# A change to a kernel

A Trainium2 kernel in Tile. Each change is traced through the code before it is run; then its result is given, and at the end why.

## The inputs

The reference program's inputs, by name, type and shape:

~~~text
x: float32 [1, 48, 48, 768]
L0_conv_qkv_w: float32 [768, 2304]
L0_conv_qkv_b: float32 [2304]
L0_conv_proj_w: float32 [768, 768]
L0_conv_proj_b: float32 [768]
L0_conv_rel_pos_h: float32 [95, 64]
L0_conv_rel_pos_w: float32 [95, 64]
L0_conv_ln1_g: float32 [768]
L0_conv_ln1_b: float32 [768]
L0_conv_ln2_g: float32 [768]
L0_conv_ln2_b: float32 [768]
L0_conv_mlp_w1: float32 [768, 3072]
L0_conv_mlp_b1: float32 [3072]
L0_conv_mlp_w2: float32 [3072, 768]
L0_conv_mlp_b2: float32 [768]
L1_conv_w1: float32 [2, 8, 96, 96]
L1_conv_b1: float32 [2, 8, 96]
L1_conv_w2: float32 [2, 8, 96, 96]
L1_conv_b2: float32 [2, 8, 96]
~~~

## The kernel

This version passes the check below. Parts that the changes do not touch are left out, as marked.

~~~python
from contextlib import ExitStack
from functools import partial
import concourse.bass as bass
import concourse.tile as tile
from concourse import mybir
from concourse.bass import ds, ts
from concourse._compat import with_exitstack
F32 = mybir.dt.float32
F32R = mybir.dt.float32r
I32 = mybir.dt.int32
AF = mybir.ActivationFunctionType
ALU = mybir.AluOpType
AX = mybir.AxisListType
PSUM = bass.MemoryType.PSUM
DRAM = bass.MemoryType.DRAM
P = 128
HW = 48
T = HW * HW
NT = T // P
C = 768
NC = C // P
HD = 64
SG = 768
FF = 4 * C
FCH = 256
TB = 768
G = 384
NB = 8
BS = C // NB
CH = C // 2
KW = HW // 2 + 1
LAM = 0.01
LOW = -3.0e38
BIG = 1.0e15
V_LN1G, V_LN1B, V_LN2G, V_LN2B, V_QB, V_KB, V_VB, V_B1 = 0, 6, 12, 18, 24, 30, 36, 42
V_N = V_B1 + FF // P
# ... lines 37 to 62 left out
):
    nc = tc.nc
    def balanced_copy(i, dst, src):
        if i % 2:
            nc.scalar.copy(dst, src)
        else:
            nc.vector.tensor_copy(dst, src)
    const = ctx.enter_context(tc.tile_pool(name="const", bufs=1))
    ident = const.tile([P, P], F32, name="ident")
    nc.sync.dma_start(out=ident, in_=c_ident)
    vec = const.tile([P, V_N], F32, name="vec")
    nc.sync.dma_start(out=vec, in_=vecs)
    eps = const.tile([P, 1], F32, name="eps")
    nc.vector.memset(eps, 1e-5)
    ones = const.tile([P, P], F32, name="ones")
    nc.vector.memset(ones, 1.0)
    def col(i):
        return vec[:, i : i + 1]
    dram = ctx.enter_context(tc.tile_pool(name="scratch", bufs=1, space=DRAM))
    z1 = [dram.tile([HW * 2 * KW, CH], F32, name=f"z1_{k}") for k in range(2)]
    z2 = [dram.tile([HW * 2 * KW, CH], F32, name=f"z2_{k}") for k in range(2)]
    q_d = [dram.tile([P, T], F32, name=f"q_d{i}") for i in range(NC)]
    k_d = [dram.tile([P, T], F32, name=f"k_d{i}") for i in range(NC)]
    v_d = dram.tile([T, C], F32, name="v_d")
    oT = dram.tile([C, T], F32, name="oT")
    big1 = ctx.enter_context(tc.tile_pool(name="big1", bufs=1))
    main = big1.tile([P, NT * C], F32, name="main")
    x1 = main.rearrange("p (t c) -> p t c", t=NT)
    shared = big1.tile([P, NC * TB + 9 * G], F32, name="shared")
    xt = shared[:, : NC * TB].rearrange("p (c t) -> p c t", c=NC)
    xs = shared[:, NC * TB :].rearrange("p (k c t) -> p k c t", k=3, c=3)
    def normalise(pool, src, hat=None):
        stats = pool.tile([P, 2, 6], F32, name="stats")
        for i in range(2):
            nc.vector.bn_stats(stats[:, i, :], src[:, ts(i, C // 2)])
        mv = pool.tile([P, 2], F32, name="mv")
        nc.vector.bn_aggr(mv, stats.rearrange("p a b -> p (a b)"))
        rstd = pool.tile([P, 1], F32, name="rstd")
        nc.scalar.activation(rstd, mv[:, 1:2], AF.Sqrt, bias=eps)
        nc.vector.reciprocal(rstd, rstd)
        if hat is None:
            hat = pool.tile([P, C], F32, name="hat", bufs=4)
        nc.vector.tensor_scalar(hat, src, mv[:, 0:1], rstd, ALU.subtract, ALU.mult)
        return hat
    def transposed(psum, hats, dst, g, gcol, bcol, tag):
        for c in range(NC):
            tp = psum.tile([P, G], F32, name="tp", tag=tag)
# ... lines 110 to 119 left out
    def left(eng, a11, a12, a21, a22, s):
        eng.tensor_tensor(s[0], a21, a22, ALU.add)
        eng.tensor_tensor(s[1], s[0], a11, ALU.subtract)
        eng.tensor_tensor(s[2], a12, s[1], ALU.subtract)
        eng.tensor_tensor(a21, a11, a21, ALU.subtract)
    def right(eng, b11, b12, b21, b22, t):
        eng.tensor_tensor(t[0], b12, b11, ALU.subtract)
        eng.tensor_tensor(t[1], b22, t[0], ALU.subtract)
        eng.tensor_tensor(t[2], b21, t[1], ALU.subtract)
        eng.tensor_tensor(b12, b22, b12, ALU.subtract)
    def sums_of_tokens(xt, xs):
        lo, hi = xt[:, 0:3], xt[:, 3:6]
        right(
            nc.vector, lo[:, :, :G], lo[:, :, G:], hi[:, :, :G], hi[:, :, G:],
            [xs[:, i] for i in range(3)],
        )
    def parts_of_tokens(xt, xs, at=slice(None)):
        blocks = [xt[:, ds(3 * i, 3), ts(j, G)] for i, j in ((0, 0), (1, 0), (0, 1), (1, 1))]
        return [a[:, :, at] for a in (*blocks, *(xs[:, i] for i in range(3)))]
    blocks = x.rearrange("(a h b w) c -> a b h w c", h=8, b=3, w=16)
    def by_rows(a):
        return a.rearrange("p (h b w) -> p b h w", h=8, b=3, w=16)
    def by_blocks(a):
        return a.rearrange("p (b h w) -> p b h w", h=8, b=3, w=16)
    with ExitStack() as flag_scope:
        flag_pool = flag_scope.enter_context(tc.tile_pool(name="flag", bufs=1))
        sums = flag_pool.tile([P, NC * (T // G)], F32, name="sums")
        inverse = flag_pool.tile([P, G], F32, name="inverse")
        nc.vector.memset(inverse, 0.0)
        col_parts = flag_pool.tile([P, 2 * T], F32, name="col_parts")
        col_hi, col_lo = (col_parts[:, ts(i, T)].bitcast(F32R) for i in range(2))
        pw = col_parts.rearrange("p (c f) -> p c f", c=NC)
        with ExitStack() as att:
            cst = att.enter_context(tc.tile_pool(name="att_const", bufs=1))
            relT = cst.tile([P, 2, 2, 112], F32, name="relT")
            select = cst.tile([P, 2, P], F32R, name="select")
            r_pool = att.enter_context(tc.tile_pool(name="att_r", bufs=2))
            b_pool = att.enter_context(tc.tile_pool(name="att_b", bufs=3))
            banks = {}
            def small_bank(name):
                return banks["small"].tile([P, G], F32, name=name, tag="small")
            copies = [0]
            def two_parts(hi, lo, src):
                both = shared[:, ds(3 * T + (copies[0] % 2) * G, G)]
                copies[0] += 1
                dims = {f"x{i}": k for i, k in enumerate(src.shape[1:])}
                names = " ".join(dims)
                both = both.rearrange(f"p ({names}) -> p {names}", **dims)
                nc.scalar.copy(both, src)
                nc.scalar.copy(hi, src)
                nc.vector.tensor_tensor(lo, both, hi.bitcast(F32), ALU.subtract)
            heads = {}
            def fetch_values(pr):
                nc.sync.dma_start(
                    out=heads[pr][2], in_=v_d[:, ts(pr, P)].rearrange("(k p) f -> p k f", p=P)
                )
            def fetch(pr, pool=None):
                if pool is None:
                    three = [shared[:, ts(i, T)] for i in range(3)]
                else:
                    three = [pool.tile([P, T], F32, name=name) for name in ("qT", "kT", "v")]
                qT, kT, v = three
                nc.sync.dma_start(out=qT, in_=q_d[pr])
                nc.sync.dma_start(out=kT, in_=k_d[pr])
                heads[pr] = qT, kT, v.rearrange("p (k f) -> p k f", k=NT)
            def columns(pr, i):
                qT = heads[pr][0].rearrange("p (c b h w) -> p b w c h", c=6, b=3, h=8)
                ps = small_bank("wp").rearrange("p (w c h) -> p w c h", w=8, h=8)
                for r in range(8):
                    w = 8 * i + r
                    for j in range(2):
                        nc.tensor.matmul(
                            ps[ts(j, 64), r], relT[:, j, 1, 47 - w : 111 - w],
                            qT[:, w // 16, w % 16], start=True, stop=True,
                        )
                hi, lo = (
                    a.rearrange("p (c b h w) -> p b w c h", c=6, b=3, h=8)[
                        :, i // 2, ds(8 * (i % 2), 8)
                    ]
                    for a in (col_hi, col_lo)
                )
                two_parts(hi, lo, ps)
            ready = {}
            def relative(pr, c):
                qT = heads[pr][0][:, ts(c, G)].rearrange("p (b h w) -> p h b w", b=3, h=8)
                hp = small_bank("hp")
                ps = hp.rearrange("p (b h w) -> p h b w", b=3, h=8)
                for r in range(8):
                    h = 8 * c + r
                    for j in range(2):
                        nc.tensor.matmul(
                            ps[ts(j, 64), r], relT[:, j, 0, 47 - h : 111 - h], qT[:, r],
                            start=True, stop=True,
                        )
                row_hi = r_pool.tile([P, G], F32R, name="row_hi")
                row_lo = r_pool.tile([P, G], F32R, name="row_lo")
                two_parts(row_hi, row_lo, hp)
                terms = b_pool.tile([P, 3, 3, G], F32R, name="terms")
                ready[pr, c] = terms
                for j in range(2):
                    for n, (row, column) in enumerate(((row_hi, col_hi), (row_lo, col_lo))):
                        for i in range(3):
                            rows = ds(64 * j + 16 * i, 16)
                            nc.sync.dma_start(
                                out=terms[ds(64 * j + 16 * n, 16), i].bitcast(F32),
                                in_=row[rows].bitcast(F32).unsqueeze(1).to_broadcast([16, 3, G]),
                            )
                            nc.sync.dma_start(
                                out=terms[ds(64 * j + 32 + 16 * n, 16), :, i].bitcast(F32),
                                in_=column[rows, ts(c, G)].bitcast(F32)
                                .unsqueeze(1).to_broadcast([16, 3, G]),
                            )
            def constants():
                nc.vector.memset(relT, 0.0)
                for j in range(2):
                    nc.sync.dma_start(out=relT[ts(j, 64), j], in_=rel)
                nc.vector.tensor_scalar(relT, relT, HD**0.5, None, ALU.mult)
                raw = shared[:, ds(3 * T + 2 * G, 2 * P)].rearrange("p (a k) -> p a k", a=2)
                for j in range(2):
                    nc.sync.dma_start(out=raw[ts(j, 64)], in_=c_select)
                nc.vector.tensor_copy(select, raw)
            def queries_keys_values(qkv):
                size = 0
                def view(*shape):
                    nonlocal size
                    n = 1
                    for k in shape:
                        n *= k
                    size += n
                    a = main[:, ds(size - n, n)]
                    if len(shape) == 2:
                        return a.rearrange("p (a b) -> p a b", b=shape[1])
                    return a.rearrange("p (a b c) -> p a b c", b=shape[1], c=shape[2])
                xt, xs = view(NC, TB), view(3, 3, G)
                pairs = [(view(NC, 2, P), view(3, 3, P)) for _ in range(2)]
                wpool = qkv.enter_context(tc.tile_pool(name="qkv_w", bufs=1))
                stage = qkv.enter_context(tc.tile_pool(name="qkv_out", bufs=7))
                upool = qkv.enter_context(tc.tile_pool(name="qkv_u", bufs=2))
                ln1 = qkv.enter_context(tc.tile_pool(name="ln1", bufs=3))
                psum = qkv.enter_context(tc.tile_pool(name="ps_qkv", bufs=1, space=PSUM))
                banks["small"] = qkv.enter_context(tc.tile_pool(name="ps_q", bufs=2, space=PSUM))
                wv = wpool.tile([P, NC, C], F32, name="wv")
                wvs = wpool.tile([P, 3, 3, CH], F32, name="wvs")
                def weights_of_values():
                    nc.sync.dma_start(
                        out=wv, in_=qkv_w[:, ds(2 * C, C)].rearrange("(c p) f -> p c f", p=P)
                    )
                    left(
                        nc.gpsimd, wv[:, 0:3, :CH], wv[:, 3:6, :CH], wv[:, 0:3, CH:], wv[:, 3:6, CH:],
                        [wvs[:, i] for i in range(3)],
                    )
                def weights_of(pr, slot):
                    w, ws = pairs[slot]
                    for i in range(2):
                        nc.sync.dma_start(
                            out=w[:, :, i],
                            in_=qkv_w[:, ds(i * C + pr * P, P)].rearrange("(c p) f -> p c f", p=P),
                        )
                    left(
                        nc.gpsimd, w[:, 0:3, 0], w[:, 3:6, 0], w[:, 0:3, 1], w[:, 3:6, 1],
                        [ws[:, i] for i in range(3)],
                    )
                    return w, ws
                arrived = {}
                def arrive(g):
                    x3 = b_pool.tile([P, 3, C], F32, name="x3", tag="terms")
                    for i in range(3):
                        nc.sync.dma_start(out=x3[:, i], in_=blocks[g, i])
                        normalise(ln1, x3[:, i], x3[:, i])
                    arrived[g] = x3
                def channels_first(g):
                    x3 = arrived[g]
                    for c0 in range(0, NC, 2):
                        tp = [psum.tile([P, G], F32, name=f"m{c0 % 4 + j}") for j in range(2)]
# ... lines 294 to 306 left out
                def seven(product):
                    bank = [psum.tile([P, G], F32, name=f"m{i}") for i in range(4)]
                    def made(i, k, first):
                        product(bank[i], k, first)
                        return bank[i]
                    m1 = upool.tile([P, G], F32, name="m1")
                    nc.scalar.copy(m1, made(0, 1, True))
                    u = upool.tile([P, G], F32, name="u")
                    nc.vector.tensor_tensor(u, made(1, 6, True), m1, ALU.add)
                    u7 = upool.tile([P, G], F32, name="u7")
# ... lines 317 to 321 left out
                def queries_and_keys(p, pr, slot):
                    w, ws = weights_of(pr, slot)
                    b11, b21, t3, b22, t1, t2, t4 = parts_of_tokens(xt, xs)
                    a11, a12, s3, a22 = (w[:, ds(3 * j, 3), i] for i in range(2) for j in range(2))
                    s1, s2, s4 = (ws[:, i] for i in range(3))
                    pairs_of = {
                        1: (a11, b11), 2: (a12, b21), 3: (s4, b22), 4: (a22, t4),
                        5: (s1, t1), 6: (s2, t2), 7: (s3, t3),
                    }
                    def product(bank, k, first):
                        a, b = pairs_of[k]
                        for c in range(3):
                            nc.tensor.matmul(
                                bank, a[:, c, :], b[:, c, :], start=(first and c == 0),
                                stop=(c == 2), skip_group_check=not first,
                            )
                    for i, j, bank, other in seven(product):
                        bias = col((V_QB, V_KB)[i - 1] + pr)
                        o = stage.tile([P, G], F32, name="o")
                        if other is None:
                            nc.scalar.activation(o, bank, AF.Identity, bias=bias)
                        else:
                            nc.vector.scalar_tensor_tensor(o, bank, bias, other, ALU.add, ALU.add)
                        nc.sync.dma_start(
                            out=(q_d, k_d)[i - 1][pr][:, ds(p * TB + (j - 1) * G, G)], in_=o
                        )
                def values(p, i):
                    b11, b21, t3, b22, t1, t2, t4 = parts_of_tokens(xt, xs, ts(i, P))
                    a11, a12, s3, a22 = (
                        wv[:, ds(3 * j, 3), ts(k, CH)] for k in range(2) for j in range(2)
                    )
                    s1, s2, s4 = (wvs[:, k] for k in range(3))
# ... lines 354 to 356 left out
                    }
                    def product(bank, k, first):
                        a, b = pairs_of[k]
                        for c in range(3):
                            nc.tensor.matmul(
                                bank, a[:, c, :], b[:, c, :], start=(first and c == 0),
                                stop=(c == 2), skip_group_check=not first,
                            )
                    for k, j, bank, other in seven(product):
                        o = stage.tile([P, G], F32, name="o")
                        if other is None:
                            nc.scalar.copy(o, bank)
                        else:
                            nc.vector.tensor_tensor(o, bank, other, ALU.add)
                        t = 6 * p + 3 * (j - 1) + i
                        nc.sync.dma_start(out=v_d[ts(t, P), ts(k - 1, CH)], in_=o)
# ... lines 373 to 390 left out
                                weights_of_values()
                            queries_and_keys(p, i, slot % 2)
                            slot += 1
                        if n == 1 and p < 2:
                            for g in (2 * p + 2, 2 * p + 3):
                                arrive(g)
                        if p == 2 and n == 0:
                            fetch(0)
                        elif p == 2 and n in (2, 3, 4):
                            for j in (0, 1):
                                columns(0, 2 * (n - 2) + j)
                        elif p == 2 and n in (5, 6, 7):
                            relative(0, n - 5)
                            if n == 6:
                                fetch_values(0)
            with tc.manual_schedule(engines={mybir.EngineType.PE}):
                with ExitStack() as qkv:
                    queries_keys_values(qkv)
                psum = att.enter_context(tc.tile_pool(name="ps_att", bufs=1, space=PSUM))
                banks["small"] = psum
                kv_b = att.enter_context(tc.tile_pool(name="att_kv_b", bufs=1))
                o_pool = att.enter_context(tc.tile_pool(name="att_o", bufs=2))
                kv = [None, kv_b]
                exps = main.rearrange("p (n j q) -> p n j q", n=18, j=2)
                RUN = 9
                def scores(pr, c, kt, p):
                    qT, kT = heads[pr][:2]
                    a, b = divmod(kt, 3)
                    sp = psum.tile([P, 2, 512], F32, name="sp", bufs=3)
                    for j in range(2):
                        at = slice(64 * j, 64 * j + 64)
                        nc.tensor.matmul(
                            sp[:, j, :G], kT[at, ts(kt, P)], qT[at, ts(c, G)],
                            start=True, stop=False,
                        )
                    for j in range(2):
                        at = slice(64 * j, 64 * j + 64)
                        nc.tensor.matmul(
                            sp[:, j, :G], select[at, a % 2], ready[pr, c][at, a // 2, b],
                            start=False, stop=True,
                        )
                    nc.scalar.activation(p, sp[:, :, :G], AF.Exp, scale=HD**-0.5)
                def products(op, v, kt0, ps, first):
                    for i in range(first, first + 3):
                        for j in range(2):
                            nc.tensor.matmul(
                                op[ts(j, 64)], v[:, kt0 + i, ts(j, 64)], ps[i][:, j, :],
                                start=(kt0 + i == 0), stop=(kt0 + i == NT - 1),
                            )
                def set_aside(op):
                    ot = o_pool.tile([P, G], F32, name="ot")
                    nc.scalar.copy(ot, op)
                    return ot
                def finish(pr, c, acc, ot):
                    den = small_bank("den")
                    for j in range(2):
                        nc.tensor.matmul(
                            den[ts(j, 64)], ones[:, 0:64], acc[:, j, :], start=True, stop=True
                        )
                    at = pr * (T // G) + c
                    rden = o_pool.tile([P, G], F32, name="rden", bufs=1)
                    nc.scalar.activation(
                        rden, den, AF.Identity, accum_out=sums[:, at : at + 1]
                    )
                    nc.vector.scalar_tensor_tensor(
                        ot, rden, col(V_VB + pr), ot, ALU.mult, ALU.add
                    )
                    nc.vector.reciprocal(rden, rden)
                    o = o_pool.tile([P, G], F32, name="o")
                    nc.vector.tensor_tensor(by_rows(o), by_blocks(ot), by_blocks(rden), ALU.mult)
                    nc.gpsimd.tensor_tensor(inverse, inverse, rden, ALU.add)
                    nc.sync.dma_start(out=oT[ts(pr, P), ts(c, G)], in_=o)
                runs = [(pr, c, u) for pr in range(NC) for c in range(T // G) for u in range(2)]
                waiting = done = op = acc = None
                for n, (pr, c, u) in enumerate(runs):
# ... lines 466 to 471 left out
                    if u == 0:
                        acc = o_pool.tile([P, 2, G], F32, name="acc")
                    made = []
                    for i in range(RUN):
# ... lines 476 to 478 left out
                        if kt:
                            nc.vector.tensor_tensor(acc, made[0] if kt == 1 else acc, p, ALU.add)
                        made.append(p)
                    small = []
                    if u and c < 3:
                        small.append(partial(relative, pr, c + 3))
                    if pr < NC - 1:
                        if (c, u) in ((3, 1), (4, 0), (4, 1)):
                            i = 2 * (2 * (c - 3) + u - 1)
                            small += [partial(columns, pr + 1, i), partial(columns, pr + 1, i + 1)]
                        if (c, u) == (5, 0):
                            small += [partial(relative, pr + 1, 0), partial(relative, pr + 1, 1)]
                        if (c, u) == (5, 1):
                            small.append(partial(relative, pr + 1, 2))
                    if u and done:
                        small.insert(1, partial(finish, *done))
                    for i in range(3):
                        if waiting and i:
                            products(*waiting, 3 * (i - 1))
                        if i < len(small):
                            small[i]()
                    if waiting:
                        products(*waiting, 6)
                        if u == 0:
                            done = (*runs[n - 1][:2], done_acc, set_aside(waiting[0]))
                    if u == 0:
                        op = psum.tile([P, G], F32, name="op")
# ... lines 506 to 511 left out
        ln2 = flag_scope.enter_context(tc.tile_pool(name="ln2", bufs=4))
        for i in range(4):
            ln2.tile([P, C], F32, name="hat")
        pj = flag_scope.enter_context(tc.tile_pool(name="proj", bufs=6))
        def residual(t):
            nc.sync.dma_start(out=x1[:, t, :], in_=x[ts(t, P), :])
            nc.gpsimd.tensor_tensor(x1[:, t, :], x1[:, t, :], pb, ALU.add)
        def outputs(t, og=None):
            if og is None:
                og = pj.tile([P, NC, P], F32, name="og")
            nc.sync.dma_start(out=og, in_=oT[:, ts(t, P)].rearrange("(c p) t -> p c t", p=P))
            return og
        def projected(psum, t, og):
            for k in range(2):
                pp = psum.tile([P, CH], F32, name="pp", tag="o")
                for c in range(NC):
                    nc.tensor.matmul(
                        pp, og[:, c, :], pw[:, c, ts(k, CH)], start=(c == 0), stop=(c == NC - 1)
                    )
                half = x1[:, t, ts(k, CH)]
                nc.vector.tensor_tensor(half, pp, half, ALU.add)
        EARLY = NT // 2
        with tc.tile_pool(name="ps_flag", bufs=1, space=PSUM) as psum, tc.tile_pool(
            name="ps_early", bufs=2, space=PSUM
        ) as psum_early, tc.manual_schedule(engines={mybir.EngineType.PE}):
            early = {t: outputs(t) for t in range(3)}
            pb = pj.tile([P, C], F32, name="pb", bufs=1)
            nc.sync.dma_start(out=pb, in_=proj_b[0, :].partition_broadcast(P))
            b2 = pj.tile([P, C], F32, name="b2_early", bufs=1)
# ... lines 541 to 543 left out
            total = flag_pool.tile([P, 2], F32, name="total")
            nc.vector.tensor_reduce(total[:, 0:1], sums, AX.X, ALU.add)
            nc.vector.tensor_reduce(total[:, 1:2], inverse, AX.X, ALU.add)
            within = flag_pool.tile([P, 2], F32, name="within")
            nc.vector.tensor_scalar(within, total, BIG, None, ALU.is_lt)
            both = flag_pool.tile([P, 1], F32, name="both")
            nc.vector.tensor_tensor(both, within[:, 0:1], within[:, 1:2], ALU.mult)
            for t in range(1, EARLY):
                if t == 2:
                    line = psum.tile([1, P], F32, name="line")
                    nc.tensor.transpose(line, both, ident)
                    all_f = flag_pool.tile([1, 1], F32, name="all_f")
                    nc.vector.tensor_reduce(all_f, line, AX.X, ALU.min)
                    all_i = flag_pool.tile([1, 1], I32, name="all_i")
# ... lines 558 to 564 left out
        with tc.If(safe < 1):
            with ExitStack() as att:
                xnT = main.rearrange("p (c t) -> p c t", c=NC)
                with tc.tile_pool(name="g_ln1", bufs=3) as ln1, tc.tile_pool(
                    name="g_ps_ln1", bufs=2, space=PSUM
                ) as psum:
                    for g in range(T // G):
                        hats = []
                        for i in range(3):
                            xi = ln1.tile([P, C], F32, name="g_xt")
                            nc.sync.dma_start(out=xi, in_=x[ts(3 * g + i, P), :])
                            hats.append(normalise(ln1, xi))
                        transposed(psum, hats, xnT, g, V_LN1G, V_LN1B, tag="m")
                psum = att.enter_context(tc.tile_pool(name="ps_gen", bufs=2, space=PSUM))
                cst = att.enter_context(tc.tile_pool(name="gen_const", bufs=1))
                w_pool = att.enter_context(tc.tile_pool(name="gen_w", bufs=1))
                q_pool = att.enter_context(tc.tile_pool(name="gen_q", bufs=1))
                p_pool = att.enter_context(tc.tile_pool(name="gen_p", bufs=2))
                s_pool = att.enter_context(tc.tile_pool(name="gen_s", bufs=2))
                relT = cst.tile([HD, 2, 112], F32, name="g_relT")
                nc.sync.dma_start(out=relT, in_=rel)
                kb = cst.tile([P, NC], F32, name="g_kb")
                nc.vector.tensor_scalar(kb, vec[:, V_KB : V_KB + NC], HD**-0.5, None, ALU.mult)
# ... lines 588 to 590 left out
                for pr in range(NC):
                    w3 = []
                    for n, name in enumerate(("g_wq", "g_wk", "g_wv")):
                        w = w_pool.tile([P, NC, P], F32, name=name)
                        nc.sync.dma_start(
                            out=w,
                            in_=qkv_w[:, ds(n * C + pr * P, P)].rearrange("(c p) f -> p c f", p=P),
                        )
                        w3.append(w)
                    wq, wk, wv = w3
                    vb = w_pool.tile([P, P], F32, name="g_vb")
                    nc.sync.dma_start(out=vb, in_=v_b[0, ts(pr, P)].partition_broadcast(P))
                    for g in range(T // G):
                        kp = psum.tile([P, G], F32, name="g_kp", tag="m")
# ... lines 605 to 615 left out
                        )
                    v = shared[:, ds(2 * T, T)].rearrange("p (k f) -> p k f", k=NT)
                    for g in range(T // G):
                        vp = psum.tile([P, 3, P], F32, name="g_vp", tag="m")
# ... lines 620 to 628 left out
                    for sg in range(T // SG):
                        q_aug = [
                            q_pool.tile([112, SG], F32, name=f"q_aug{j}", tag=f"q_aug{j}", bufs=2)
                            for j in range(2)
                        ]
                        for i in range(2):
                            qp = psum.tile([P, G], F32, name="qp", tag="m")
                            for c in range(NC):
                                nc.tensor.matmul(
                                    qp, wq[:, c, :], xnT[:, c, ds(sg * SG + i * G, G)],
                                    start=(c == 0), stop=(c == NC - 1),
                                )
# ... lines 641 to 648 left out
                        for i in range(2):
                            hp = psum.tile([P, G], F32, name="g_hp", tag="m")
                            for r in range(8):
                                h = sg * 16 + i * 8 + r
                                for j in range(2):
                                    nc.tensor.matmul(
                                        hp[ts(j, 64), ts(r, HW)],
                                        relT[:, 0, 47 - h : 111 - h],
                                        q_aug[j][0:64, ds((i * 8 + r) * HW, HW)],
                                        start=True, stop=True,
                                    )
                            nc.scalar.copy(q_aug[0][64:112, ts(i, G)], hp[0:48, :])
                            nc.vector.tensor_copy(q_aug[1][64:112, ts(i, G)], hp[64:112, :])
                        rwT = q_pool.tile([P, SG], F32, name="rwT")
                        q_by_w = [q.rearrange("p (h w) -> p w h", w=HW) for q in q_aug]
                        rwT_by_w = rwT.rearrange("p (h w) -> p w h", w=HW)
                        for i in range(2):
                            wp = psum.tile([P, 24, 16], F32, name="g_wp", tag="m")
                            for r in range(24):
                                w = i * 24 + r
                                for j in range(2):
                                    nc.tensor.matmul(
                                        wp[ts(j, 64), r, :],
                                        relT[:, 1, 47 - w : 111 - w],
                                        q_by_w[j][0:64, w, :],
                                        start=True, stop=True,
                                    )
                            balanced_copy(i, rwT_by_w[:, ts(i, 24), :], wp)
                        rw = q_pool.tile([P, SG // P, P], F32, name="rw")
                        for i in range(2):
                            rp = psum.tile([P, 3, P], F32, name="g_rp", tag="m")
# ... lines 680 to 682 left out
                        for j in range(2):
                            for qt in range(SG // P):
                                s = p_pool.tile([P, T], F32, name="s")
                                mx = s_pool.tile([P, T // G], F32, name="mx")
                                by_col = (
                                    rw[:, qt, ds(64 * j, HW)].unsqueeze(1).to_broadcast([P, 8, HW])
                                )
                                for g in range(T // G):
                                    sp = psum.tile([P, G], F32, name="g_sp", tag="s")
# ... lines 692 to 700 left out
                                nmx = s_pool.tile([P, 1], F32, name="nmx")
                                nc.vector.tensor_reduce(nmx, mx, AX.X, ALU.max, negate=True)
                                den = s_pool.tile([P, 1], F32, name="g_den")
                                nc.scalar.activation(s, s, AF.Exp, bias=nmx, accum_out=den)
                                rden = s_pool.tile([P, 1], F32, name="rden")
                                nc.vector.reciprocal(rden, den)
                                diag = s_pool.tile([P, P], F32, name="diag")
                                nc.gpsimd.tensor_scalar(diag, ident, rden, None, ALU.mult)
                                op = psum.tile([P, P], F32, name="g_op", tag="o")
                                for kg in range(NT // 3):
                                    tp = psum.tile([P, 3, P], F32, name="tpp", tag="t")
                                    for i in range(3):
                                        nc.tensor.transpose(tp[:, i, :], s[:, ts(3 * kg + i, P)], ident)
                                    pT = s_pool.tile([P, 3, P], F32, name="pT", bufs=4)
# ... lines 715 to 721 left out
                                bp = psum.tile([P, P], F32, name="bp", tag="m")
                                nc.tensor.matmul(bp, ones, diag, start=True, stop=True)
                                rows = slice(64 * j, 64 * j + 64)
                                bc = s_pool.tile([P, P], F32, name="bc")
                                nc.scalar.copy(bc[rows, :], bp[rows, :])
                                ot = s_pool.tile([P, P], F32, name="ot_g")
                                nc.vector.tensor_tensor(ot[rows, :], op[rows, :], bc[rows, :], ALU.mult)
                                nc.sync.dma_start(
                                    out=oT[ds(pr * P + 64 * j, 64), ds(sg * SG + qt * P, P)],
                                    in_=ot[rows, :],
                                )
            with tc.tile_pool(name="g_ps_proj", bufs=2, space=PSUM) as psum:
# ... lines 734 to 739 left out
        with tc.tile_pool(name="ps_proj", bufs=2, space=PSUM) as psum:
            hats = []
            for t in range(EARLY, NT):
                projected(psum, t, later[t] if t in later else outputs(t))
                n = t - EARLY
                if n < 6:
                    hats.append(normalise(ln2, x1[:, n, :]))
                    nc.gpsimd.tensor_tensor(x1[:, n, :], x1[:, n, :], b2, ALU.add)
                if n in (2, 5):
# ... lines 749 to 752 left out
    with ExitStack() as mlp:
        bias = mlp.enter_context(tc.tile_pool(name="mlp_const", bufs=1))
        b2 = bias.tile([P, C], F32, name="b2")
        nc.sync.dma_start(out=b2, in_=mlp_b2[0, :].partition_broadcast(P))
        rows_dft = bias.tile([P, 6, 2 * 2 * KW], F32, name="rows_dft")
        nc.sync.dma_start(out=rows_dft, in_=c_rows)
        psum = mlp.enter_context(tc.tile_pool(name="ps_mlp", bufs=1, space=PSUM))
        hpool = mlp.enter_context(tc.tile_pool(name="mlp_h", bufs=2))
        upool = mlp.enter_context(tc.tile_pool(name="mlp_u", bufs=2))
        wpool = mlp.enter_context(tc.tile_pool(name="mlp_w", bufs=2))
        n_f = FF // FCH
        kept = {}
        def hidden(p, n):
            w = wpool.tile([P, NC, FCH], F32, name="w1")
# ... lines 767 to 769 left out
            ws = wpool.tile([P, 3, 3, P], F32, name="w1s")
            a11, a12, a21, a22 = (w[:, ds(3 * j, 3), ts(i, P)] for i in range(2) for j in range(2))
            left(nc.gpsimd, a11, a12, a21, a22, [ws[:, i] for i in range(3)])
            v = wpool.tile([P, 2, C], F32, name="w2")
# ... lines 774 to 776 left out
            vs = wpool.tile([P, 3, CH], F32, name="w2s")
# ... lines 778 to 781 left out
            h = hpool.tile([P, 2, TB], F32, name="hT")
            hs = hpool.tile([P, 3, G], F32, name="hs", bufs=1)
            kept[p, n] = h, hs, v, vs
            bank = [psum.tile([P, G], F32, name=f"h{i}") for i in range(4)]
            def product(i, a, b, start):
                for c in range(3):
                    nc.tensor.matmul(
                        bank[i], a[:, c, :], b[:, c, :],
                        start=(start and c == 0), stop=(c == 2), skip_group_check=not start,
                    )
            def gelu(i, k, src):
                nc.scalar.activation(
                    h[:, i, ts(k, G)], src, AF.Gelu, bias=col(V_B1 + 2 * n + i)
                )
            def summed(src, other, name, bufs=2):
                t = upool.tile([P, G], F32, name=name, bufs=bufs)
                nc.vector.tensor_tensor(t, src, other, ALU.add)
                return t
            b11, b21, t3, b22, t1, t2, t4 = parts_of_tokens(xt, xs)
            s1, s2, s4 = (ws[:, i] for i in range(3))
            product(0, a11, b11, True)
            m1 = upool.tile([P, G], F32, name="m1")
            nc.scalar.copy(m1, bank[0])
            product(1, s2, t2, True)
            u = summed(bank[1], m1, "u")
            yield
            product(2, a21, t3, True)
            u7 = summed(bank[2], u, "u7")
            product(3, s1, t1, True)
            gelu(1, 1, summed(bank[3], u7, "c", 3))
            yield
            product(0, a12, b21, False)
            gelu(0, 0, bank[0])
            product(2, a22, t4, False)
            gelu(1, 0, summed(bank[2], u, "c", 3))
            product(3, s4, b22, False)
            gelu(0, 1, summed(bank[3], u, "c", 3))
            left(
                nc.vector, h[:, 0, :G], h[:, 1, :G], h[:, 0, G:], h[:, 1, G:],
# ... lines 821 to 824 left out
        def added(p, n, i):
            h, hs, v, vs = kept[p, n]
            bank = [psum.tile([P, CH], F32, name=f"o{k}") for k in range(4)]
            if n == 0:
                acc[i] = upool.tile([P, CH], F32, name=f"acc{i}", bufs=1)
            a11, a12, s3, a22 = (
                h[:, f, ds(k * G + i * P, P)] for f, k in ((0, 0), (1, 0), (0, 1), (1, 1))
            )
            s1, s2, s4 = (hs[:, k, ts(i, P)] for k in range(3))
# ... lines 834 to 839 left out
            def product(k, a, b, start, *into):
                nc.tensor.matmul(bank[k], a, b, start=start, stop=True, skip_group_check=not start)
                for dst in into:
                    nc.vector.tensor_tensor(dst, bank[k], dst, ALU.add)
            nc.tensor.matmul(bank[0], a11, b11, start=True, stop=True)
            if n == 0:
                nc.vector.tensor_copy(acc[i], bank[0])
            else:
                nc.vector.tensor_tensor(acc[i], bank[0], acc[i], ALU.add)
            product(1, s2, t2, True, acc[i])
            product(2, s3, t3, True, x22)
# ... lines 851 to 858 left out
        def rows_forward(p):
            for k in range(2):
                for g in (2 * p, 2 * p + 1):
                    for a, parts in enumerate(((0,), (1, 2), (3, 4), (5,))):
                        zp = psum.tile([2 * 2 * KW, CH], F32, name="zp", tag=f"o{a}")
# ... lines 864 to 868 left out
                        zt = upool.tile([2 * 2 * KW, CH], F32, name="zt", bufs=4)
# ... lines 870 to 872 left out
        def normalised(p, i):
            t = 6 * p + i
            hats[i] = hpool.tile([P, C], F32, name="hat2", bufs=6)
            normalise(upool, x1[:, t, :], hats[i])
            nc.gpsimd.tensor_tensor(x1[:, t, :], x1[:, t, :], b2, ALU.add)
        def turned():
            for j in range(2):
                for c in range(NC):
                    tp = psum.tile([P, G], F32, name="tp2", tag=f"h{c % 4}")
# ... lines 882 to 908 left out
    with ExitStack() as sp:
        psum = sp.enter_context(tc.tile_pool(name="ps_spec", bufs=2, space=PSUM))
        cst = sp.enter_context(tc.tile_pool(name="spec_const", bufs=1))
        zin = sp.enter_context(tc.tile_pool(name="spec_in", bufs=2))
        mid = sp.enter_context(tc.tile_pool(name="spec_mid", bufs=2))
        size = 0
        def view(rows, *shape):
            nonlocal size
            n = 1
            for k in shape:
                n *= k
            size += n
            names = "abc"[: len(shape)]
            dims = dict(zip(names, shape))
            return shared[:rows, ds(size - n, n)].rearrange(
                f"p ({' '.join(names)}) -> p {' '.join(names)}", **dims
            )
# ... lines 926 to 933 left out
        d1 = cst.tile([BS, 2, NB], F32, name="d1")
# ... lines 935 to 948 left out
        NBH = NB // 2
        class Unit:
            def __init__(self, half, k0):
                self.half, self.k0 = half, k0
                self.nk = min(4, KW - k0)
                self.n = self.nk * HW
                self.zz = []
            def load(self):
                self.zi = zin.tile([2 * HW, 4, CH], F32, name="zi", bufs=3)
                nc.sync.dma_start(
                    out=self.zi[:, : self.nk, :],
                    in_=z1_h[self.half][:, self.k0 : self.k0 + self.nk, :],
                )
            def columns(self, i):
                if i == 0:
                    self.xf = mid.tile([BS, NBH, 2, 4, HW], F32, name="xf")
                if i >= self.nk:
                    return
                fp = psum.tile([BS, NBH, 2, HW], F32, name="fp", tag="f")
                for b in range(NBH):
                    nc.tensor.matmul(
                        fp[:, b].rearrange("p t h -> p (t h)"), self.zi[:, i, ts(b, BS)], cols,
                        start=True, stop=True,
                    )
                balanced_copy(i, self.xf[:, :, :, i, :], fp)
            def first(self, i):
                if i == 0:
                    self.o1 = mid.tile([BS, NBH, 2, 4 * HW], F32, name="o1")
# ... lines 977 to 980 left out
                lp = psum.tile([BS, 2, 4 * HW], F32, name="lp", tag="l")
# ... lines 982 to 994 left out
            def second(self, i):
                k, b = 2 * (i // 2), 2 * (i % 2)
                if k >= self.nk:
                    return
                m = min(2, self.nk - k) * HW
                if b == 0:
                    self.zz.append(mid.tile([2 * HW, NBH, 2, BS], F32, name="zz", bufs=5))
                zz = self.zz[-1]
                at = NBH * self.half + b
                mp = psum.tile([2 * HW, 2, 2, BS], F32, name="mp2", tag="m")
                for e in range(2):
                    dst = mp[:m, e].rearrange("p t o -> p (t o)")
                    for t, w in enumerate((a2, a2i)):
                        nc.tensor.matmul(
                            dst, self.o1[:, b + e, t, ds(k * HW, m)],
                            w[:, at + e].rearrange("p t o -> p (t o)"),
                            start=(t == 0), stop=(t == 1),
# ... lines 1012 to 1014 left out
                cl = mid.tile([2 * HW, C // 2], F32, name="cl", bufs=3)
                nc.vector.tensor_scalar(cl[:m], flat, LAM, -LAM, ALU.min, ALU.max)
                nc.gpsimd.tensor_tensor(flat, flat, cl[:m], ALU.subtract)
            def back(self, i):
                k, t = 2 * (i // 2), i % 2
                if k >= self.nk:
                    return
                m = min(2, self.nk - k) * HW
                zz = self.zz[i // 2]
                if t == 0:
                    self.y = mid.tile([2 * HW, 2, CH], F32, name="y", bufs=3)
                yp = psum.tile([2 * HW, NBH, BS], F32, name="yp", tag="y")
# ... lines 1027 to 1036 left out
        def rows_back(half, g):
            zo = zin.tile([4 * KW, 4, CH], F32, name="zo", bufs=3)
# ... lines 1039 to 1042 left out
            for i in range(3):
                yt = mid.tile([P, CH], F32, name="yt", bufs=4)
                rp = psum.tile([P, CH], F32, name="rps", tag="f")
# ... lines 1046 to 1054 left out
        def pieces(gens):
            for gen in gens:
                yield from gen
# ... lines 1058 to 1072 left out
def _constants():
# ... lines 1074 to 1117 left out
    }
    return {name: np.ascontiguousarray(a, np.float32) for name, a in made.items()}
def _laid_out(x, given):
    import numpy as np
    w = {name: np.asarray(a) for name, a in given.items()}
    def columns(v):
        return v.reshape(-1, P).T
    vecs = np.concatenate(
        [
# ... lines 1127 to 1156 left out
    }
    return {name: np.ascontiguousarray(a) for name, a in arrays.items()}
def kernel(x, **given):
    import concourse.bacc as _bacc
# ... lines 1161 to 1165 left out
    for name, a in {**_laid_out(x, given), **_constants()}.items():
        arrays[f"in_{name}_dram"] = a
        args.append(
            nc.dram_tensor(
# ... lines 1170 to 1172 left out
    args.append(nc.dram_tensor("out_0_dram", (T, C), F32, kind="ExternalOutput").ap())
    with _tile.TileContext(nc) as tc:
        block_then_afno(tc, *args)
    r = _run(nc, [arrays], core_ids=[0])
    return r.results[0]["out_0_dram"].reshape(1, HW, HW, C)
~~~

## The check

Each version is built for the chip and then run in the instruction-level simulator with its race detector on. The run must end, and the outputs must be finite and agree with the reference within bounds. A version can fail by a data race, a semaphore race, a deadlock, NaN or inf, wrong values, a read of memory that it has not written, or a refusal by the build. The simulator fills memory that was never written with NaN and refuses most reads of bytes that still belong to an earlier tile. Tile gives a tile its slot at its first write; tiles of one tag take their slots in the order in which the code first writes them, while other ready work may be reordered; a deadlock over slots is found when the kernel is built. The race detector takes semaphore waits and drains, with what follows from them, as order. Queue order serves between TensorE's matmuls and transposes, except in the row-tile case below; on another engine it does not order a compute instruction's write after an earlier compute instruction's read, whatever the distance. It also counts as data races, when nothing orders them, two engines on one PSUM bank and 32-partition quadrant, reads included; two matmuls from different row tiles of one tiling mode into one bank and quadrant; and two Pool instructions in which different Q7 cores both read or both write the same 16 partitions, the cores being counted from each operand's start partition. A wait on an engine's compute instruction covers its earlier compute instructions. Most reads of SBUF or PSUM bytes last written under another tensor's name are refused, padding included.

## Change 1, to the kernel above

~~~diff
--- before.py
+++ after.py
@@ -155,9 +155,14 @@
             select = cst.tile([P, 2, P], F32R, name="select")
             r_pool = att.enter_context(tc.tile_pool(name="att_r", bufs=2))
             b_pool = att.enter_context(tc.tile_pool(name="att_b", bufs=3))
-            banks = {}
-            def small_bank(name):
-                return banks["small"].tile([P, G], F32, name=name, tag="small")
+            banks = []
+            def small_banks(psum, n):
+                banks[:] = [psum.tile([P, G], F32, name=f"small{i}") for i in range(n)]
+                for bank in banks:
+                    nc.vector.memset(bank, 0.0)
+            def small_bank():
+                banks.append(banks.pop(0))
+                return banks[-1]
             copies = [0]
             def two_parts(hi, lo, src):
                 both = shared[:, ds(3 * T + (copies[0] % 2) * G, G)]
@@ -184,12 +189,12 @@
                 heads[pr] = qT, kT, v.rearrange("p (k f) -> p k f", k=NT)
             def columns(pr, i):
                 qT = heads[pr][0].rearrange("p (c b h w) -> p b w c h", c=6, b=3, h=8)
-                ps = small_bank("wp").rearrange("p (w c h) -> p w c h", w=8, h=8)
+                ps = small_bank().rearrange("p (w c h) -> p w c h", w=8, h=8)
                 for r in range(8):
                     w = 8 * i + r
                     for j in range(2):
                         nc.tensor.matmul(
-                            ps[ts(j, 64), r], relT[:, j, 1, 47 - w : 111 - w],
+                            ps[ds(64 * j, HW), r], relT[:, j, 1, 47 - w : 95 - w],
                             qT[:, w // 16, w % 16], start=True, stop=True,
                         )
                 hi, lo = (
@@ -202,13 +207,13 @@
             ready = {}
             def relative(pr, c):
                 qT = heads[pr][0][:, ts(c, G)].rearrange("p (b h w) -> p h b w", b=3, h=8)
-                hp = small_bank("hp")
+                hp = small_bank()
                 ps = hp.rearrange("p (b h w) -> p h b w", b=3, h=8)
                 for r in range(8):
                     h = 8 * c + r
                     for j in range(2):
                         nc.tensor.matmul(
-                            ps[ts(j, 64), r], relT[:, j, 0, 47 - h : 111 - h], qT[:, r],
+                            ps[ds(64 * j, HW), r], relT[:, j, 0, 47 - h : 95 - h], qT[:, r],
                             start=True, stop=True,
                         )
                 row_hi = r_pool.tile([P, G], F32R, name="row_hi")
@@ -257,7 +262,7 @@
                 upool = qkv.enter_context(tc.tile_pool(name="qkv_u", bufs=2))
                 ln1 = qkv.enter_context(tc.tile_pool(name="ln1", bufs=3))
                 psum = qkv.enter_context(tc.tile_pool(name="ps_qkv", bufs=1, space=PSUM))
-                banks["small"] = qkv.enter_context(tc.tile_pool(name="ps_q", bufs=2, space=PSUM))
+                small_banks(qkv.enter_context(tc.tile_pool(name="ps_q", bufs=1, space=PSUM)), 2)
                 wv = wpool.tile([P, NC, C], F32, name="wv")
                 wvs = wpool.tile([P, 3, 3, CH], F32, name="wvs")
                 def weights_of_values():
@@ -407,7 +412,7 @@
                 with ExitStack() as qkv:
                     queries_keys_values(qkv)
                 psum = att.enter_context(tc.tile_pool(name="ps_att", bufs=1, space=PSUM))
-                banks["small"] = psum
+                small_banks(psum, 1)
                 kv_b = att.enter_context(tc.tile_pool(name="att_kv_b", bufs=1))
                 o_pool = att.enter_context(tc.tile_pool(name="att_o", bufs=2))
                 kv = [None, kv_b]
@@ -442,7 +447,7 @@
                     nc.scalar.copy(ot, op)
                     return ot
                 def finish(pr, c, acc, ot):
-                    den = small_bank("den")
+                    den = small_bank()
                     for j in range(2):
                         nc.tensor.matmul(
                             den[ts(j, 64)], ones[:, 0:64], acc[:, j, :], start=True, stop=True
~~~

### Trace

1. The hunks, in order.
   - Hunk 1: `banks` becomes a list. `small_banks(psum, n)` makes n tiles `small{i}`, [128, 384] F32, and memsets each on VectorE. `small_bank()` rotates the list and returns its new last element.
   - Hunk 2 (`columns`): the output becomes `ps[ds(64 * j, HW), r]`, 48 partitions, and the stationary slice `47 - w : 95 - w`, 48 columns.
   - Hunk 3 (`relative`): the same, with `h` for `w`.
   - Hunk 4: pool `ps_q` goes from `bufs=2` to `bufs=1` and two tiles are made in it.
   - Hunk 5: one persistent tile is made in `ps_att`.
   - Hunk 6 (`finish`): `den = small_bank()`, still written at 64 partitions per j.

2. PSUM space and tags. `ps_q` used to hold one tag of two slots. It now holds `small0` and `small1`, one slot each, so two banks either way (384 × 4 = 1536 bytes, padded to one 2 KiB bank). Distinct names, with no `tag=` given, give distinct slots in a `bufs=1` pool, as `m0` to `m3` require in `seven`, where four tiles are live together. In `ps_att`, `sp` takes 3 slots × 2 banks = 6, `op` 1 and `small0` 1, which makes 8. The total does not grow.

3. Rotation. With two banks [s0, s1], the first call pops s0, appends it, and returns `banks[-1]` = s0; the second returns s1, the third s0. With one bank every call returns s0. `banks[:] = [...]` replaces the contents in place, so after the qkv stack closes no printed call can still reach the old tiles. Printed uses inside qkv are `columns(0, 0..5)` and `relative(0, 0..2)`; later ones follow `small_banks(psum, 1)`. Callers in the left-out lines cannot be checked.

4. Slices and shapes. First trip, w = 0: relT columns 47:95, 48 wide, inside 112. Middle, w = 24: 23:71. Last, w = 47: 0:48. Output row m therefore takes relT column 47 - w + m for m in 0..47, exactly the first 48 rows of the former 64. In `columns` the output per r is [48, 6, 8] against a moving operand [128, 6, 8]; in `relative` it is [48, 3, 16] against [128, 3, 16]. Shapes agree.

5. Legality. Outputs start at partitions 0 and 64 and span 0–47 and 64–111. Column starts 0 and 64 are valid column positions, and neither span leaves its 64-column half. The contraction still covers 128 partitions, so no two different row tiles appear. The memset is fp32 on VectorE into PSUM, which is a 4-byte write and permitted.

6. Do rows 48–63 and 112–127 now get read unwritten? `two_parts(hi, lo, ps)` does `nc.scalar.copy(both, src)` and `nc.scalar.copy(hi, src)` over all 128 partitions, so yes, the matmuls skip bytes that are read. Who wrote them: `nc.vector.memset(bank, 0.0)` covers 128 partitions and all 384 columns, under the same tile. After hunk 5 the new tile gets its own memset before any matmul touches it. The 128 columns of bank padding are not read. Defined data, same name.

7. Does `start=True` spoil those rows? The Trainium skill, on PSUM, states that the first matmul of a group clears written bits over the bank and the written quadrants, not data; bytes it does not write keep their old values. For M = 48 the region is 64 partitions, rows 48–63 included, so bits there are cleared and then set while the zeros stay. Every small-bank matmul in sight has `start=True, stop=True`, so none adds onto an inactive row. In the passing loop, r = 1..7 also clear the bits of r = 0's columns, and those are read afterwards. The `den` matmuls overwrite all 128 partitions with `start=True`, and the skill's point that inactive bits become set has nothing to act on.

8. What do rows 48–63 hold later? In qkv, always zero. In `ps_att`, zero until the first `finish`; then `den` leaves softmax sums there. Example: a `finish` runs as `small[1]`, then a `columns` on the same bank copies the stale sums into rows 48–63 of `col_hi`. Is that consumed? The readers in `relative` use `rows = ds(64 * j + 16 * i, 16)` with i in 0..2: rows 0–47 and 64–111. The broadcasts from `row` and `column` both use it, so the stale rows reach no `terms`. `col_parts` is later viewed as `pw`; its load is not printed, but the rows there were equally unrelated before.

   Could the stale rows be non-finite? The sums are finite when the exponentials are, and `hi` of a finite sum leaves a finite `lo`. If a sum overflowed, the unread `lo` could become NaN, but this needs scores that already break the fast path.

9. Order on a persistent bank. Formerly each use was a new tile with a slot release; now it is one tile reused. Trip: `relative` matmuls write s0, ScalarE copies twice, then `den` matmuls write s0 again. Tile records accesses per tile and makes the second TensorE write wait for the ScalarE reads. `lo` is computed from `both` and `hi`, never from PSUM, so no VectorE read of the bank hangs over. For `den`, the `activation` into `rden` is the only reader, and the next writer waits on it. VectorE's memset precedes the first matmul by a tracked write-after-write, which also keeps both engines off the bank together. ScalarE's read of the zero rows follows the memset through that same chain.

10. Can the persistent tile deadlock? With TensorE in written order, the wait for s0 is on ScalarE copies of an earlier use, which depend only on earlier matmuls and on `shared` and `r_pool` space. The single-slot `small` tag gave the same wait at the same points. The new memset in `ps_att` waits for the qkv PSUM readers, all written earlier, and none of them needs a later TensorE instruction. The cycle is not there.

11. Forecast. No fault was followed to a failure. The riskiest access is the ScalarE read of rows 48–63 and 112–127, which the narrower matmuls no longer write; `nc.vector.memset(bank, 0.0)` closes it, and `rows = ds(64 * j + 16 * i, 16)` keeps leftover `den` sums out of results. Remaining doubt is in unseen callers and in how the simulator treats the uncovered part of a quadrant. The version is expected to pass.

Verdict before the run: it passes the check (chance of passing: 87 in 100).

### Result

The version passed the check. It also gave the right result on a Trainium2 chip.

## Why change 1 passed

A near version read memory that it had not written, or went out of bounds:

~~~text
RuntimeError: Attempt to read data for psum tensor wp_1504 (id: 121) accessed memory that's partially uninitialized
~~~

From that version to this one:

~~~diff
--- before.py
+++ after.py
@@ -156,7 +156,12 @@
             r_pool = att.enter_context(tc.tile_pool(name="att_r", bufs=2))
             b_pool = att.enter_context(tc.tile_pool(name="att_b", bufs=3))
-            banks = {}
-            def small_bank(name):
-                return banks["small"].tile([P, G], F32, name=name, tag="small")
+            banks = []
+            def small_banks(psum, n):
+                banks[:] = [psum.tile([P, G], F32, name=f"small{i}") for i in range(n)]
+                for bank in banks:
+                    nc.vector.memset(bank, 0.0)
+            def small_bank():
+                banks.append(banks.pop(0))
+                return banks[-1]
             copies = [0]
             def two_parts(hi, lo, src):
@@ -185,5 +190,5 @@
             def columns(pr, i):
                 qT = heads[pr][0].rearrange("p (c b h w) -> p b w c h", c=6, b=3, h=8)
-                ps = small_bank("wp").rearrange("p (w c h) -> p w c h", w=8, h=8)
+                ps = small_bank().rearrange("p (w c h) -> p w c h", w=8, h=8)
                 for r in range(8):
                     w = 8 * i + r
@@ -203,5 +208,5 @@
             def relative(pr, c):
                 qT = heads[pr][0][:, ts(c, G)].rearrange("p (b h w) -> p h b w", b=3, h=8)
-                hp = small_bank("hp")
+                hp = small_bank()
                 ps = hp.rearrange("p (b h w) -> p h b w", b=3, h=8)
                 for r in range(8):
@@ -258,5 +263,5 @@
                 ln1 = qkv.enter_context(tc.tile_pool(name="ln1", bufs=3))
                 psum = qkv.enter_context(tc.tile_pool(name="ps_qkv", bufs=1, space=PSUM))
-                banks["small"] = qkv.enter_context(tc.tile_pool(name="ps_q", bufs=2, space=PSUM))
+                small_banks(qkv.enter_context(tc.tile_pool(name="ps_q", bufs=1, space=PSUM)), 2)
                 wv = wpool.tile([P, NC, C], F32, name="wv")
                 wvs = wpool.tile([P, 3, 3, CH], F32, name="wvs")
@@ -408,5 +413,5 @@
                     queries_keys_values(qkv)
                 psum = att.enter_context(tc.tile_pool(name="ps_att", bufs=1, space=PSUM))
-                banks["small"] = psum
+                small_banks(psum, 1)
                 kv_b = att.enter_context(tc.tile_pool(name="att_kv_b", bufs=1))
                 o_pool = att.enter_context(tc.tile_pool(name="att_o", bufs=2))
@@ -443,5 +448,5 @@
                     return ot
                 def finish(pr, c, acc, ot):
-                    den = small_bank("den")
+                    den = small_bank()
                     for j in range(2):
                         nc.tensor.matmul(
~~~

The place that could most easily have broken is the read of partitions 48–63 and 112–127. The matmuls of `columns` and `relative` now write only `ps[ds(64 * j, HW), r]`, which is 0–47 and 64–111, while `two_parts` still runs `nc.scalar.copy(both, src)` and `nc.scalar.copy(hi, src)` over all 128 partitions.

The near version kept a fresh tile per call, `small_bank("wp")`, with the narrow outputs. It was refused: "psum tensor wp_1504 ... partially uninitialized". The lines that differ make the banks persistent, one tile per bank for the life of its pool, and write each whole with `nc.vector.memset(bank, 0.0)` before its first matmul. So every byte read was written under the tile's own name.

The PSUM skill page states that a `first_mm` matmul clears bits, not data, so the unwritten rows keep their zeros through each `start=True`. The Tile scheduler tracks the reuse of one tile, so each later matmul waits for ScalarE's copies.

After a `finish` the rows hold `den` sums instead. They are copied but not used: `rows = ds(64 * j + 16 * i, 16)`, i from 0 to 2, picks only 0–47 and 64–111 for `terms`.

The trace in hindsight. The forecast was right. Steps 6 and 8 decided it: the memset covers the rows that the matmuls skip, and `rows` keeps leftover values out of `terms`. The near version's message confirms that without the memset these rows are refused.

The code bears out step 8 in "zero until the first `finish`; then `den` leaves softmax sums there". Step 10 is too narrow in "depend only on earlier matmuls and on `shared` and `r_pool` space": in `columns` the copy into `hi` writes `col_parts`, so it also waits for the earlier DMAs that read `col_hi`, and in `finish` the reader of the bank writes `rden` and `sums`. These waits were there before the change, so the forecast stands.

The doubt of step 11 about the uncovered part of a quadrant is settled for this run: the version passed in the simulator and gave the right result on the chip. Nothing printed tests step 8's remark on an overflowing sum. Callers and the load of `pw` in left-out lines stayed unseen.

To carry over. When matmuls are narrowed to fewer output partitions while the evacuating copy still reads all 128, check that something writes the skipped PSUM rows under the same tile name before the first read, and that no consumer uses what later users leave there.
